# A change to a kernel

A Trainium2 kernel in Tile for eight cores. Each change is traced through the code before it is run; then its result is given, and at the end why.

## The inputs

From the reference program:

~~~python
kernel_name = 'mk_early_fusion_d1_tok_img256_r4_fdeaf4'
~~~

The reference program's inputs, by name, type and shape, before any split over the cores:

~~~text
x: bfloat16 [8, 64, 128, 64]
txt: bfloat16 [8, 32, 64]
L0_tok_W: bfloat16 [64, 1152]
L0_attn_w_qkv: bfloat16 [192, 64]
L0_attn_w_proj: bfloat16 [64, 64]
L0_attn_b_proj: bfloat16 [64]
L0_ffn_gate_w: bfloat16 [64, 8]
L0_ffn_gate_b: bfloat16 [8]
L0_ffn_W1: bfloat16 [8, 64, 128]
L0_ffn_b1: bfloat16 [8, 128]
L0_ffn_W2: bfloat16 [8, 128, 64]
L0_ffn_b2: bfloat16 [8, 64]
~~~

## The kernel

This version passes the check below.

~~~python
import numpy as np
import concourse.bass as bass
import concourse.tile as tile
from concourse import mybir
F32 = mybir.dt.float32
F16 = mybir.dt.float16
BF16 = mybir.dt.bfloat16
I32 = mybir.dt.int32
ALU = mybir.AluOpType
ACTF = mybir.ActivationFunctionType
AX = mybir.AxisListType
ENG = mybir.EngineType
SAFE = (74.0 / 64.0) ** 2
SHIFT = 0.125
def input_shard_spec():
    m = ("core_a", "core_b", "hbm")
    return {"x": (m, None, None, None), "txt": (m, None, None)}
def kernel(tc, ins, outs):
    nc = tc.nc
    x, txt = ins["x"], ins["txt"]
    out = outs[0]
    p = np.arange(16)[None, :]
    f = np.arange(9)[:, None]
    ang = 2 * np.pi * f * p / 16
    dft_np = np.concatenate([np.cos(ang) / 4, -np.sin(ang) / 4], 0).astype(np.float16)
    const_np = np.zeros((128, 324), np.float16)
    const_np[:, 0:128] = np.eye(128)
    const_np[0:64, 128:192] = const_np[0:64, 192:256] = np.eye(64) - 1.0 / 64
    const_np[64, 128:256] = 1.0 / (64 * SHIFT)
    const_np[0:64, 256:320] = np.kron(np.eye(4), np.ones((16, 16)))
    const_np[0:64, 320:324] = np.kron(np.eye(4), np.ones((16, 1)))
    c_dft = nc.inline_tensor(dft_np, name="c_dft")
    c_const = nc.inline_tensor(const_np, name="c_const")
    with (
        tc.sbuf_pool(name="const", bufs=1) as cp,
        tc.sbuf_pool(name="work", bufs=2) as wk,
        tc.sbuf_pool(name="pp", bufs=4) as ppool,
        tc.psum_pool(name="ps", bufs=2) as ps,
        tc.psum_pool(name="pm", bufs=3) as pm,
        tc.psum_pool(name="po", bufs=1) as po,
        tc.manual_schedule(engines={ENG.PE, ENG.Activation, ENG.DVE, ENG.SP}),
    ):
        eps = cp.tile([128, 1], F32, name="eps")
        nc.vector.memset(eps[:], 1e-5)
        warm = cp.tile([128, 1], F32, name="warm")
        nc.scalar.activation(warm[:], eps[:], ACTF.Sqrt)
        dft = cp.tile([18, 16], F16, name="dft")
        nc.sync.dma_start(out=dft[:], in_=c_dft[:, :])
        wf = cp.tile([18, 64, 64], BF16, name="wf")
        nc.sync.dma_start(out=wf[:], in_=ins["L0_tok_W"][:, :].rearrange("d (r c) -> r d c", r=18))
        wqkv = cp.tile([64, 3, 64], BF16, name="wqkv")
        tx = cp.tile([32, 64], BF16, name="tx")
        nc.gpsimd.dma_start(out=tx[:], in_=txt[0])
        xs = cp.tile([128, 17, 4, 64], BF16, name="xs")
        xv = x[0].rearrange("c (n h j) v -> h c n (j v)", n=16, h=2, j=4)
        xsf = xs[:].rearrange("p n j v -> p n (j v)")
        cst = cp.tile([128, 324], F16, name="cst")
        for lo, hi in ((0, 6), (6, 9), (9, 16)):
            if lo == 6:
                nc.sync.dma_start(out=cst[:], in_=c_const[:, :])
                nc.sync.dma_start(out=wqkv[:], in_=ins["L0_attn_w_qkv"][:, :].rearrange("(s r) c -> r s c", s=3))
            for h in range(2):
                nc.sync.dma_start(out=xsf[64 * h:64 * h + 64, lo:hi], in_=xv[h][:, lo:hi])
        ident = cst[:, 0:128]
        cen = cst[0:65, 128:256]
        hmask = cst[0:64, 256:320]
        hsel = cst[0:64, 320:324]
        w1r = cp.tile([65, 1032], BF16, name="w1r")
        nc.sync.dma_start(out=w1r[0:64, 0:1024].rearrange("k (e m) -> k e m", e=8), in_=ins["L0_ffn_W1"][:, :, :].rearrange("e k m -> k e m"))
        nc.sync.dma_start(out=w1r[64:65, 0:1024].rearrange("k (e m) -> k e m", e=8), in_=ins["L0_ffn_b1"][:, :].unsqueeze(0))
        nc.sync.dma_start(out=w1r[0:64, 1024:1032], in_=ins["L0_ffn_gate_w"][:, :])
        nc.sync.dma_start(out=w1r[64:65, 1024:1032], in_=ins["L0_ffn_gate_b"][:].unsqueeze(0))
        wpn = cp.tile([64, 64], BF16, name="wpn")
        nc.sync.dma_start(out=wpn[:], in_=ins["L0_attn_w_proj"][:, :])
        wpa = cp.tile([65, 64], BF16, name="wpa")
        nc.sync.dma_start(out=wpa[64:65, :], in_=ins["L0_attn_b_proj"][:].unsqueeze(0))
        w2 = cp.tile([128, 8, 64], BF16, name="w2")
        nc.sync.dma_start(out=w2[:], in_=ins["L0_ffn_W2"][:, :, :].rearrange("e k m -> k e m"))
        b2 = cp.tile([8, 64], BF16, name="b2")
        nc.sync.dma_start(out=b2[:], in_=ins["L0_ffn_b2"][:, :])
        wqT = cp.tile([64, 4, 32], BF16, name="wqT")
        wkT = cp.tile([64, 4, 32], BF16, name="wkT")
        nc.vector.memset(wqT[:], 0.0)
        nc.vector.memset(wkT[:], 0.0)
        vbd = cp.tile([128, 4, 17], F16, name="vbd")
        nc.vector.memset(vbd[:], 0.0)
        kbd = cp.tile([128, 4, 32], BF16, name="kbd")
        nc.vector.memset(kbd[:], 0.0)
        qbd = cp.tile([128, 4, 32], BF16, name="qbd")
        nc.vector.memset(qbd[:], 0.0)
        nmx = cp.tile([128, 1056], BF16, name="nmx")
        nc.vector.memset(nmx[:], 0.0)
        kone = cp.tile([128, 1], F32, name="kone")
        nc.vector.memset(kone[:], 0.0)
        for h in range(4):
            nc.vector.memset(kone[32 * h:32 * h + 1, :], 1.0)
        qm = cp.tile([128, 4, 1024], BF16, name="qm")
        nc.vector.memset(qm[:], 0.0)
        va = cp.tile([128, 8, 4, 17], F16, name="va")
        nc.gpsimd.memset(va[:, :, :, 16:17], 1.0)
        for h in range(4):
            nc.gpsimd.memset(vbd[32 * h:32 * h + 32, h, 16:17], 1.0)
        wvT = cp.tile([64, 64], BF16, name="wvT")
        for h in range(2):
            nc.gpsimd.tensor_copy(xs[64 * h:64 * h + 64, 16], xs[64:128, 15, 3:4, :].to_broadcast([64, 4, 64]))
        oT = cp.tile([65, 1056], F16, name="oT")
        identb = cp.tile([128, 128], BF16, name="identb")
        identf = cp.tile([128, 128], F32, name="identf")
        nc.gpsimd.tensor_copy(identf[:], ident)
        x2T = cp.tile([128, 1056], F16, name="x2T")
        w1c = cp.tile([128, 8, 128], F16, name="w1c")
        gwc = cp.tile([64, 8], F16, name="gwc")
        hnT = cp.tile([64, 1056], F16, name="hnT")
        q_sb = cp.tile([128, 1024], BF16, name="q_sb")
        k_sb = cp.tile([128, 1024], BF16, name="k_sb")
        h_sb = cp.tile([128, 9, 64], F32, name="h_sb")
        h1 = cp.tile([128, 9, 64], F32, name="h1")
        obs = {
            0: cp.tile([128, 5, 64], BF16, name="ob0"),
            1: cp.tile([128, 4, 64], BF16, name="ob1"),
        }
        wz = cp.tile([128, 512], BF16, name="wz")
        nc.gpsimd.memset(wz[:], 0.0)
        def warm_up(d, n):
            for _ in range(n):
                nc.tensor.matmul(d, lhsT=wz[:, 0:128], rhs=wz[:], start=True, stop=True)
        def keep_warm(n, tag):
            d = misc([128, 512], F32, "kw" + tag)
            warm_up(d[:], n)
        def misc(shape, dt, name):
            return pm.tile(shape, dt, tag="m", name=name)
        def wt_pool(shape, dt, name):
            return po.tile(shape, dt, tag="o", name=name)
        side = []
        def chain(*ops):
            for op in ops:
                op()
                if side:
                    side.pop(0)()
        def stats(src, n, tag, mv=None):
            P = src.shape[0]
            st = wk.tile([128, 4, 6], F32, name="st" + tag, tag="st")
            if mv is None:
                mv = wk.tile([128, 4, 2], F32, name="mv" + tag, tag="mv", bufs=4)
            chain(*[lambda i=i: nc.vector.bn_stats(st[:P, i, :], src[:, i, :]) for i in range(n)])
            chain(*[lambda i=i: nc.vector.bn_aggr(mv[:P, i, :], st[:P, i, :]) for i in range(n)])
            return mv
        def rstd_sqrt(mv, P, n, tag):
            v = wk.tile([128, 5], F32, name="v" + tag, tag="v")
            nc.scalar.activation(v[:P, :n], mv[:P, :n, 1], ACTF.Sqrt, bias=eps[:P])
            return v
        def rstd_recip(v, P, n, tag):
            y = wk.tile([128, 5], F32, name="y" + tag, tag="y", bufs=4)
            nc.vector.reciprocal(y[:P, :n], v[:P, :n])
            return y
        def rstd_act(mv, P, n, tag):
            return rstd_recip(rstd_sqrt(mv, P, n, tag), P, n, tag)
        def rstd_start(mv, P, n, tag):
            v = wk.tile([128, 5], F32, name="v" + tag, tag="v")
            y = wk.tile([128, 5], F32, name="y" + tag, tag="y", bufs=4)
            t = wk.tile([128, 5], F32, name="t" + tag, tag="t")
            ti = wk.tile([128, 5], I32, name="ti" + tag, tag="ti")
            chain(
                lambda: nc.vector.tensor_scalar(v[:P, :n], mv[:P, :n, 1], 1e-5, None, op0=ALU.add),
                lambda: nc.vector.tensor_scalar(ti[:P, :n], v[:P, :n].bitcast(I32), 1, None, op0=ALU.logical_shift_right),
                lambda: nc.vector.tensor_scalar(y[:P, :n].bitcast(I32), ti[:P, :n], -1.0, float(0x5F3759DF), op0=ALU.mult, op1=ALU.add),
            )
            if n == 2:
                nc.vector.tensor_scalar(v[:P, :n], v[:P, :n], -0.5, None, op0=ALU.mult)
            return y, v, t
        def rstd_step(yvt, P, n):
            y, v, t = yvt
            if n == 2:
                for i in range(2):
                    yi, vi = y[:P, i:i + 1], v[:P, i:i + 1]
                    nc.vector.scalar_tensor_tensor(t[:P, i:i + 1], yi, vi, yi, op0=ALU.mult, op1=ALU.mult)
                chain(
                    lambda: None,
                    lambda: nc.vector.scalar_tensor_tensor(y[:P, :n], t[:P, :n], 1.5, y[:P, :n], op0=ALU.add, op1=ALU.mult),
                )
                return
            chain(
                lambda: nc.vector.tensor_tensor(t[:P, :n], y[:P, :n], y[:P, :n], op=ALU.mult),
                lambda: nc.vector.scalar_tensor_tensor(t[:P, :n], t[:P, :n], -0.5, v[:P, :n], op0=ALU.mult, op1=ALU.mult),
                lambda: nc.vector.scalar_tensor_tensor(y[:P, :n], t[:P, :n], 1.5, y[:P, :n], op0=ALU.add, op1=ALU.mult),
            )
        def rstd_dve(mv, P, n, tag):
            yvt = rstd_start(mv, P, n, tag)
            rstd_step(yvt, P, n)
            rstd_step(yvt, P, n)
            return yvt[0]
        def apply(src, dst, mv, y, i0, n, pool_from=None):
            P = src.shape[0]
            for i in range(n):
                d, sr = dst[:, i], src[:, i, :]
                if len(d.shape) == 3:
                    sr = sr.unsqueeze(1).to_broadcast([P, 2, 64])
                eng = nc.gpsimd if pool_from is not None and i >= pool_from else nc.vector
                eng.tensor_scalar(d, sr, mv[:P, i0 + i, 0:1], y[:P, i0 + i:i0 + i + 1], op0=ALU.subtract, op1=ALU.mult)
        def transposes(src, n, tag, pool=None):
            P = src.shape[0]
            tp = (pool or misc)([64, 512], F16, "tp" + tag)
            for i in range(n):
                nc.tensor.transpose(tp[:, i * P:(i + 1) * P], src[:, i, :], ident[0:P, 0:P])
            return tp
        M = cp.tile([128, 2, 2, 2, 4, 16], F16, name="M")
        Mv = M[:].rearrange("p g t b j d -> p b j g d t")
        wd = cp.tile([64, 2, 64], BF16, name="wd")
        gr = wt_pool([64, 2, 64], F32, "gr")
        for g in range(2):
            mp = misc([128, 16, 16], F32, f"mp{g}")
            for dd in range(16):
                d = 32 * g + 2 * dd
                nc.tensor.matmul(mp[:, dd, :], lhsT=wf[:, d:d + 2, :].rearrange("r a c -> r (a c)"), rhs=dft[:], start=True, stop=True)
            if g == 1:
                nc.vector.tensor_copy(identb[:], ident)
                wt = ps.tile([64, 4, 64], BF16, tag="s", name="wt")
                for s in range(3):
                    nc.tensor.transpose(wt[:, s, :], wqkv[:, s, :], identb[0:64, 0:64])
            mpv = mp[:].rearrange("p d (b h j) -> p h b j d", b=2, h=2, j=4)
            for d2 in range(2):
                for h in range(2):
                    src = mpv[64 * d2:64 * d2 + 64, h]
                    dst = M[64 * h:64 * h + 64, g, d2]
                    if g == 0:
                        nc.vector.tensor_copy(dst, src)
                    else:
                        nc.scalar.copy(dst, src)
            if g == 1:
                nc.vector.tensor_scalar(wd[:, 0, :], wt[:, 0, :], 0.25, None, op0=ALU.mult)
                nc.vector.tensor_copy(wd[:, 1, :], wt[:, 1, :])
        nc.vector.tensor_scalar(wqT[:, :, 1:17], wt[:, 0, :].rearrange("p (h d) -> p h d", h=4), 0.25, None, op0=ALU.mult)
        nc.vector.tensor_copy(wkT[:, :, 1:17], wt[:, 1, :].rearrange("p (h d) -> p h d", h=4))
        wq2 = wqT[:].rearrange("p h d -> p (h d)")
        wk2 = wkT[:].rearrange("p h d -> p (h d)")
        nc.vector.tensor_copy(wvT[:], wt[:, 2, :])
        hself = cp.tile([64, 4], F32, name="hself")
        nc.gpsimd.tensor_copy(hself[:], hsel)
        nc.vector.tensor_copy(h_sb[0:32, 8, :], tx[:])
        mvt = stats(h_sb[0:32, 8:9, :], 1, "t")
        mv01 = wk.tile([128, 4, 2], F32, name="mvf01", tag="mv", bufs=4)
        hnt = wk.tile([32, 1, 64], F16, name="hnt", tag="hnt")
        def tokens(tiles, hp, t0=0):
            for t, i in enumerate(tiles, t0):
                k = 0
                for b in range(2):
                    for j in range(4):
                        for a in range(2):
                            n = 8 * (i // 4) + 4 * a + i % 4
                            nc.tensor.matmul(hp[64 * a:64 * a + 64, t, :], lhsT=xs[:, n + b, j, :], rhs=Mv[:, b, j], start=(k == 0), stop=(k == 7))
                        k += 1
        hpa = misc([128, 2, 64], F32, "hpa")
        tokens((0,), hpa)
        for i in range(2):
            nc.tensor.matmul(gr[:, i, :], lhsT=wd[:, i, :], rhs=wd[:, i, :], start=True, stop=True)
        gk = cp.tile([64, 64], F32, name="gk")
        nc.vector.tensor_tensor(gk[:], gr[:, 1, :], hmask, op=ALU.mult)
        nc.vector.tensor_tensor(gk[:], gr[:, 0, :], gk[:], op=ALU.mult)
        rs = cp.tile([64, 1], F32, name="rs")
        nc.vector.tensor_reduce(rs[:], gk[:], axis=AX.X, op=ALU.add)
        tokens((1,), hpa, 1)
        hpb = misc([128, 2, 64], F32, "hpb")
        tokens((2,), hpb)
        tokens((3,), hpb, 1)
        fs = wt_pool([1, 4], F32, "fs")
        nc.tensor.matmul(fs[:], lhsT=rs[:], rhs=hself[:], start=True, stop=True)
        tpk = ps.tile([128, 2, 512], F32, tag="s", name="tpk")
        kw = tpk[:, 1, :]
        warm_up(kw, 1)
        hp23 = wt_pool([128, 4, 64], F32, "hp23")
        tokens(range(4, 8), hp23)
        stats(hpa[:], 2, "f0", mv01[:, 0:2])
        yt = rstd_act(mvt, 32, 1, "t")
        fm = cp.tile([1, 1], F32, name="fm")
        nc.vector.tensor_reduce(fm[:], fs[:], axis=AX.X, op=ALU.max)
        flag = cp.tile([1, 1], I32, name="flag")
        nc.vector.tensor_scalar(flag[:], fm[:], SAFE, None, op0=ALU.is_gt)
        stats(hpb[:], 2, "f1", mv01[:, 2:4])
        vt01 = rstd_sqrt(mv01, 128, 4, "f01")
        nc.scalar.activation(warm[:], eps[:], ACTF.Exp)
        apply(h_sb[0:32, 8:9, :], hnt[:], mvt, yt, 0, 1)
        y01 = rstd_recip(vt01, 128, 4, "f01")
        hn01 = wk.tile([128, 4, 64], F16, name="hn01", tag="hn")
        apply(hpa[:], hn01[:, 0:2, :], mv01, y01, 0, 2)
        apply(hpb[:], hn01[:, 2:4, :], mv01, y01, 2, 2)
        mv23 = stats(hp23[:], 4, "f23")
        def front_T(c, hn):
            tp = transposes(hn, 2, f"f{c}")
            nc.vector.tensor_copy(hnT[:, 256 * c:256 * c + 256], tp[:, 0:256])
        def front_qk(c):
            cols = slice(256 * c, 256 * c + 256)
            kp = misc([128, 256], F32, f"kp{c}")
            qp = ps.tile([128, 256], F32, tag="s", name="qp0") if c == 0 else misc([128, 256], F32, f"qp{c}")
            nc.tensor.matmul(kp[:], lhsT=wk2, rhs=hnT[:, cols], start=True, stop=True)
            nc.tensor.matmul(qp[:], lhsT=wq2, rhs=hnT[:, cols], start=True, stop=True)
            return kp, qp
        def front_k(c, kq):
            cols = slice(256 * c, 256 * c + 256)
            if c == 0:
                nc.scalar.activation(k_sb[:, cols], kq[0][:], ACTF.Identity, bias=kone[:])
            else:
                nc.vector.tensor_scalar(k_sb[:, cols], kq[0][:], kone[:], None, op0=ALU.add)
        def front_q(c, kq):
            cols = slice(256 * c, 256 * c + 256)
            if c == 0:
                nc.vector.tensor_copy(q_sb[:, cols], kq[1][:])
            else:
                nc.vector.tensor_tensor(q_sb[:, cols], kq[1][:], nmx[:, cols], op=ALU.add)
            eng = nc.vector if c < 2 else nc.gpsimd
            for h in range(4):
                r = slice(32 * h, 32 * h + 32)
                eng.tensor_copy(qm[r, h, cols], q_sb[r, cols])
        tpx = [ps.tile([64, 512], F16, tag="s", name="tpx0")[:], tpk[0:64, 0, :].bitcast(F16)]
        for t in range(4):
            if t % 2 == 0:
                warm_up(kw, 1)
            if t == 2:
                unsafe = nc.values_load(flag[0:1, 0:1], engines=(ENG.PE, ENG.DVE), min_val=0, max_val=1)
            nc.tensor.transpose(tpx[t // 2][:, 128 * (t % 2):128 * (t % 2) + 128], hn01[:, t, :], ident)
        nc.tensor.transpose(tpx[1][:, 256:288], hnt[:, 0, :], ident[0:32, 0:32])
        nc.scalar.copy(hnT[:, 0:256], tpx[0][:, 0:256])
        kq0 = front_qk(0)
        front_k(0, kq0)
        front_q(0, kq0)
        nc.vector.tensor_copy(hnT[:, 256:512], tpx[1][:, 0:256])
        nc.vector.tensor_copy(hnT[:, 1024:1056], tpx[1][:, 256:288])
        nc.scalar.copy(h_sb[:, 0:2, :], hpa[:])
        nc.scalar.copy(h_sb[:, 2:4, :], hpb[:])
        nc.scalar.copy(h_sb[:, 4:8, :], hp23[:])
        def row_maxima():
            def sm(shape, dt, name):
                return ps.tile(shape, dt, tag="s", name=name)
            hnB = cp.tile([64, 1056], F16, name="hnB")
            qB = cp.tile([128, 1056], BF16, name="qB")
            kB = cp.tile([128, 1056], BF16, name="kB")
            hb = cp.tile([128, 4, 64], F16, name="hbB")
            for c in range(2):
                hc = h_sb[:, 4 * c:4 * c + 4, :]
                mv = stats(hc, 4, f"B{c}")
                y = rstd_dve(mv, 128, 4, f"B{c}")
                apply(hc, hb[:], mv, y, 0, 4)
                tp = transposes(hb[:], 4, f"B{c}", sm)
                nc.vector.tensor_copy(hnB[:, 512 * c:512 * c + 512], tp[:])
            nc.vector.tensor_copy(hnB[:, 1024:1056], hnT[:, 1024:1056])
            for lo in (0, 352, 704):
                qk = ps.tile([128, 2, 512], F32, tag="s", name=f"qkB{lo}")
                nc.tensor.matmul(qk[:, 0, 0:352], lhsT=wq2, rhs=hnB[:, lo:lo + 352], start=True, stop=True)
                nc.tensor.matmul(qk[:, 1, 0:352], lhsT=wk2, rhs=hnB[:, lo:lo + 352], start=True, stop=True)
                nc.vector.tensor_copy(qB[:, lo:lo + 352], qk[:, 0, 0:352])
                nc.vector.tensor_copy(kB[:, lo:lo + 352], qk[:, 1, 0:352])
            nm = cp.tile([128, 4, 32], BF16, name="nmB")
            nc.vector.memset(nm[:], 0.0)
            ma = cp.tile([128, 2], F32, name="maB")
            for t in range(9):
                P = 32 if t == 8 else 128
                for h in range(4):
                    r = slice(32 * h, 32 * h + 32)
                    lq = qB[r, 128 * t:128 * t + P]
                    s = ps.tile([128, 2, 512], F32, tag="s", name=f"sB{t}_{h}")
                    for j in range(2):
                        nc.tensor.matmul(s[0:P, j, :], lhsT=lq, rhs=kB[r, 512 * j:512 * j + 512], start=True, stop=True)
                    s2 = sm([128, 32], F32, f"sxB{t}_{h}")
                    nc.tensor.matmul(s2[0:P], lhsT=lq, rhs=kB[r, 1024:1056], start=True, stop=True)
                    nc.vector.tensor_reduce(ma[0:P, 0:1], s[0:P].rearrange("p a b -> p (a b)"), axis=AX.X, op=ALU.max)
                    nc.vector.tensor_reduce(ma[0:P, 1:2], s2[0:P], axis=AX.X, op=ALU.max)
                    nc.vector.tensor_tensor(ma[0:P, 0:1], ma[0:P, 0:1], ma[0:P, 1:2], op=ALU.max)
                    nc.vector.tensor_scalar(nm[0:P, h, 0:1], ma[0:P, 0:1], -1.0, None, op0=ALU.mult)
                nt = sm([128, 128], BF16, f"ntB{t}")
                nc.tensor.transpose(nt[:, 0:P], nm[0:P].rearrange("p h d -> p (h d)"), identb[0:P, 0:P])
                nc.vector.tensor_copy(nmx[:, 128 * t:128 * t + P], nt[:, 0:P])
            for h in range(4):
                nc.vector.tensor_copy(qm[32 * h:32 * h + 1, h, 0:256], nmx[32 * h:32 * h + 1, 0:256])
                nc.vector.tensor_copy(q_sb[32 * h:32 * h + 1, 0:256], nmx[32 * h:32 * h + 1, 0:256])
        with tc.If(unsafe > 0, preferred_fallthrough_block=False):
            row_maxima()
        yvt23 = rstd_start(mv23, 128, 4, "f23")
        rstd_step(yvt23, 128, 4)
        nc.gpsimd.memset(oT[64:65, :], 1.0)
        nc.gpsimd.memset(obs[0][:, 4, :], 0.0)
        def front_v(c):
            vp = misc([128, 2, 64], F32, f"vp{c}")
            for t in range(2):
                nc.tensor.matmul(vp[:, t, :], lhsT=hnT[:, 256 * c + 128 * t:256 * c + 128 * t + 128], rhs=wvT[:], start=True, stop=True)
            nc.vector.tensor_copy(va[:, 2 * c:2 * c + 2, :, 0:16], vp[:].rearrange("p t (h d) -> p t h d", h=4))
        kbd2 = kbd[:].rearrange("p h d -> p (h d)")
        qbd2 = qbd[:].rearrange("p h d -> p (h d)")
        def front_text():
            qk_t = misc([128, 128], F32, "qk_t")
            tcols = hnT[:, 1024:1056]
            nc.tensor.matmul(qk_t[:, 0:32], lhsT=wq2, rhs=tcols, start=True, stop=True)
            nc.tensor.matmul(qk_t[:, 32:64], lhsT=wk2, rhs=tcols, start=True, stop=True)
            for h in range(4):
                r = slice(32 * h, 32 * h + 32)
                nc.tensor.matmul(qk_t[r, 64:80], lhsT=tcols, rhs=wvT[:, 16 * h:16 * h + 16], start=True, stop=True)
            for h in range(4):
                r = slice(32 * h, 32 * h + 32)
                nc.vector.tensor_tensor(qbd[r, h, :], qk_t[r, 0:32], nmx[r, 1024:1056], op=ALU.add)
                nc.vector.tensor_scalar(kbd[r, h, :], qk_t[r, 32:64], kone[r], None, op0=ALU.add)
                nc.vector.tensor_copy(vbd[r, h, 0:16], qk_t[r, 64:80])
        def gen_front23():
            rstd_step(yvt23, 128, 4)
            hn = wk.tile([128, 4, 64], F16, name="hn23", tag="hn")
            apply(h_sb[:, 4:8, :], hn[:], mv23, yvt23[0], 0, 4)
            yield 2
            for c in (2, 3):
                front_T(c, hn[:, 2 * c - 4:2 * c - 2, :])
                yield 1
                kq = front_qk(c)
                front_k(c, kq)
                front_q(c, kq)
                yield 1
                front_v(c)
                yield 1
            front_text()
            yield 1
            wp = misc([64, 64], BF16, "wp")
            nc.tensor.transpose(wp[:], wpn[:], identb[0:64, 0:64])
            nc.vector.tensor_copy(wpa[0:64, :], wp[:])
            yield 1
            for j in range(2):
                we = misc([128, 512], F32, f"we{j}")
                nc.tensor.matmul(we[:], lhsT=cen, rhs=w1r[:, 512 * j:512 * j + 512], start=True, stop=True)
                nc.vector.tensor_copy(w1c[:, 4 * j:4 * j + 4, :].rearrange("p e m -> p (e m)"), we[:])
                yield 1
            wg = misc([128, 8], F32, "wg")
            nc.tensor.matmul(wg[:], lhsT=cen, rhs=w1r[:, 1024:1032], start=True, stop=True)
            nc.vector.tensor_copy(gwc[:], wg[0:64, :])
        T0 = {0: 0, 2: 4, 3: 6, 1: 8}
        NT = {0: 4, 2: 2, 3: 2, 1: 1}
        COL = {0: 0, 2: 512, 3: 768, 1: 1024}
        o_ps = {}
        started = set()
        def av(c, idx, lhsT, rhs):
            if c not in o_ps:
                o_ps[c] = misc([128, 1, 4, 17], F32, "o1") if c == 1 else po.tile([128, 4, 4, 17], F32, tag="o", name=f"o{c}")
            nc.tensor.matmul(o_ps[c][idx], lhsT=lhsT, rhs=rhs, start=c not in started, stop=False, skip_group_check=True)
            started.add(c)
        PACKED = {(0, 0, 3, 1), (0, 0, 5, 0), (2, 4, 0, 1), (2, 4, 4, 0), (3, 6, 2, 0)}
        class Unit:
            def __init__(self, c, qt, nq, kts, hp):
                self.a = (c, qt, nq, kts, hp)
            def S(self):
                c, qt, nq, kts, hp = self.a
                w = 128 * nq
                self.s = ps.tile([128, 2, 512], F32, tag="s", name=f"s{c}_{qt}_{kts[0]}_{hp}")
                for ki, kt in enumerate(kts):
                    for j in range(2):
                        h, keys, cols = 2 * hp + j, slice(128 * kt, 128 * kt + 128), slice(128 * qt, 128 * qt + w)
                        if (c, qt, kts[0], hp) in PACKED:
                            r = slice(32 * h, 32 * h + 32)
                            lhsT, rhs = k_sb[r, keys], q_sb[r, cols]
                        else:
                            lhsT, rhs = k_sb[:, keys], qm[:, h, cols]
                        nc.tensor.matmul(self.s[:, j, w * ki:w * ki + w], lhsT=lhsT, rhs=rhs, start=True, stop=True)
            def E(self):
                c, qt, nq, kts, hp = self.a
                self.p = ppool.tile([128, 2, 512], BF16, tag="pt", name=f"p{c}_{qt}_{kts[0]}_{hp}")
                nc.scalar.activation(self.p[:], self.s[:], ACTF.Exp)
            def AV(self):
                c, qt, nq, kts, hp = self.a
                w = 128 * nq
                for j in range(2):
                    h = 2 * hp + j
                    for ki, kt in enumerate(kts):
                        for t in range(nq):
                            av(c, np.s_[:, qt + t - T0[c], h, :], self.p[:, j, w * ki + 128 * t:w * ki + 128 * t + 128], va[:, kt, h, :])
        class TextKeys:
            def __init__(self, c):
                self.c = c
            def S(self):
                c = self.c
                w = 128 * NT[c]
                self.s = misc([128, 512], F32, f"sx{c}")
                nc.tensor.matmul(self.s[:, 0:w], lhsT=kbd2, rhs=q_sb[:, COL[c]:COL[c] + w], start=True, stop=True)
            def E(self):
                w = 128 * NT[self.c]
                self.p = ppool.tile([128, 512], BF16, tag="pt", name=f"px{self.c}")
                nc.scalar.activation(self.p[:, 0:w], self.s[:, 0:w], ACTF.Exp)
            def AV(self):
                for t in range(NT[self.c]):
                    av(self.c, np.s_[:, t, :, :], self.p[:, 128 * t:128 * t + 128], vbd[:])
        class TextQueries:
            def S(self):
                self.s = ps.tile([128, 8, 128], F32, tag="s", name="st")
                for kt in range(8):
                    nc.tensor.matmul(self.s[:, kt, :], lhsT=k_sb[:, 128 * kt:128 * kt + 128], rhs=qbd2, start=True, stop=True)
                self.s2 = misc([128, 128], F32, "stt")
                nc.tensor.matmul(self.s2[:], lhsT=kbd2, rhs=qbd2, start=True, stop=True)
            def E(self):
                self.p = ppool.tile([128, 8, 128], BF16, tag="pt", name="ptx")
                nc.scalar.activation(self.p[:], self.s[:], ACTF.Exp)
                self.p2 = ppool.tile([128, 128], BF16, tag="ptt", name="ptt", bufs=1)
                nc.scalar.activation(self.p2[:], self.s2[:], ACTF.Exp)
            def AV(self, heads=(0,)):
                for h in heads:
                    for kt in range(8):
                        av(1, np.s_[0:32, 0, h, :], self.p[:, kt, 32 * h:32 * h + 32], va[:, kt, h, :])
                    av(1, np.s_[0:32, 0, h, :], self.p2[:, 32 * h:32 * h + 32], vbd[:, h, :])
        cws, cwTs, cwBs = {}, {}, {}
        mvs = {k: cp.tile([128, n, 2], F32, name=f"mv_{k}") for k, n in ((0, 5), (2, 2), (3, 2))}
        zs = {k: cp.tile([128, n, 8], F32, name=f"z_{k}") for k, n in ((0, 5), (2, 2), (3, 2))}
        mks = {k: cp.tile([128, n, 8], F32, name=f"mk_{k}") for k, n in ((0, 5), (2, 2), (3, 2))}
        nc.gpsimd.memset(mvs[0][:], 1.0)
        nc.gpsimd.memset(zs[0][:], 0.0)
        nc.gpsimd.memset(mks[0][:], 0.0)
        WAIT = {0: (2, 1, 2, 1, 1, 2, 1, 2, 3), 2: (2, 1, 1, 1, 2, 1, 1, 1, 1), 3: (1,) * 9}
        cw_dram = {(c, t): nc.dram_tensor(f"cw_dram{c}_{t}", [8, w], F16) for c, t, w in ((1, 0, 32), (0, 0, 128), (0, 2, 128))}
        def post_head(on, mv, h1c, parts):
            for c, n, P, i0 in parts:
                rc = wk.tile([128, 16], F32, name=f"rc{c}", tag="rc")
                ov = o_ps[c][0:P, 0:n].rearrange("p t h d -> p (t h) d")
                nc.vector.reciprocal(rc[0:P, 0:4 * n], ov[:, :, 16])
                nc.vector.tensor_tensor(
                    on[0:P, i0:i0 + n].rearrange("p t (h d) -> p (t h) d", h=4), ov[:, :, 0:16],
                    rc[0:P, 0:4 * n].unsqueeze(2).to_broadcast([P, 4 * n, 16]), op=ALU.mult)
            yield
            for c, n, P, i0 in parts:
                tp = transposes(on[0:P, i0:i0 + n], n, f"o{c}")
                nc.vector.tensor_copy(oT[0:64, COL[c]:COL[c] + n * P], tp[:, 0:n * P])
            yield
            for c, n, P, i0 in parts:
                pj = misc([128, 4, 64], F32, f"pj{c}")
                for t in range(n):
                    nc.tensor.matmul(pj[0:P, t, :], lhsT=oT[:, COL[c] + P * t:COL[c] + P * t + P], rhs=wpa[:], start=True, stop=True)
                h1c[c] = h1[0:P, T0[c]:T0[c] + n, :]
                chain(lambda: nc.vector.tensor_tensor(h1c[c], pj[0:P, 0:n, :], h_sb[0:P, T0[c]:T0[c] + n, :], op=ALU.add))
                stats(h1c[c], n, f"p{c}", mv[0:P, i0:i0 + n])
            yield
        def post_text():
            on = wk.tile([128, 5, 64], F16, name="ont", tag="on")
            for _ in post_head(on, mvs[0], {}, [(1, 1, 32, 4)]):
                yield 1
        def post(k):
            parts = [(0, 4, 128, 0), (1, 1, 32, 4)] if k == 0 else [(k, 2, 128, 0)]
            N = 5 if k == 0 else 2
            W = WAIT[k]
            mv, z, mk = mvs[k], zs[k], mks[k]
            h1c, xns, gs = {}, {}, {}
            on = wk.tile([128, 5, 64], F16, name=f"on{k}", tag="on")
            head = post_head(on, mv, h1c, parts[:1])
            for n in range(3):
                next(head)
                yield W[n]
            if k == 0:
                h1c[1] = h1[0:32, 8:9, :]
            yvt = rstd_start(mv, 128, N, f"p{k}")
            rstd_step(yvt, 128, N)
            yield W[3]
            rstd_step(yvt, 128, N)
            y = yvt[0]
            yield W[4]
            for c, n, P, i0 in parts:
                xns[c] = wk.tile([128, n, 2, 64], F16, name=f"xn{c}", tag=f"xn{n}")
                apply(h1c[c], xns[c][0:P], mv, y, i0, n, {1: 0}.get(c))
            yield W[5]
            for c, n, P, i0 in parts:
                col = COL[c]
                tx2 = misc([128, 512], F16, f"tx{c}")
                for i in range(n):
                    nc.tensor.transpose(tx2[:, i * P:(i + 1) * P], xns[c][0:P, i].rearrange("p a d -> p (a d)"), ident[0:P, 0:P])
                nc.vector.tensor_scalar(x2T[:, col:col + n * P], tx2[:, 0:n * P], SHIFT, None, op0=ALU.add)
            yield W[6]
            for c, n, P, i0 in parts:
                g = misc([128, 4, 8], F32, f"g{c}")
                for t in range(n):
                    nc.tensor.matmul(g[0:P, t, :], lhsT=x2T[0:64, COL[c] + P * t:COL[c] + P * t + P], rhs=gwc[:], start=True, stop=True)
                m8 = wk.tile([128, 4, 8], F32, name=f"m8{c}", tag="m8")
                for t in range(n):
                    nc.vector.max(m8[0:P, t, :], g[0:P, t, :])
                nc.vector.tensor_tensor(z[0:P, i0:i0 + n], g[0:P, 0:n], m8[0:P, 0:n, 0:1].to_broadcast([P, n, 8]), op=ALU.subtract)
                nc.vector.tensor_tensor(mk[0:P, i0:i0 + n], g[0:P, 0:n], m8[0:P, 0:n, 1:2].to_broadcast([P, n, 8]), op=ALU.is_ge)
            yield W[7]
            th = wk.tile([128, 5, 8], F32, name=f"th{k}", tag="th")[:, 0:N]
            nc.scalar.activation(th, z[:], ACTF.Tanh, scale=0.5)
            dn = wk.tile([128, 5, 8], F32, name=f"dn{k}", tag="dn")[:, 0:N]
            sm = wk.tile([128, 5], F32, name=f"sm{k}", tag="sm")[:, 0:N]
            cw = cp.tile([128, N, 8], F16, name=f"cw{k}")
            ops = [
                lambda: nc.vector.tensor_scalar(dn, th, -1.0, 1.0, op0=ALU.mult, op1=ALU.add),
                lambda: nc.vector.reciprocal(dn, dn),
                lambda: nc.vector.scalar_tensor_tensor(th, th, 1.0, dn, op0=ALU.add, op1=ALU.mult),
                lambda: nc.vector.tensor_reduce(sm, th, axis=AX.X, op=ALU.add),
                lambda: nc.vector.reciprocal(sm, sm),
                lambda: nc.vector.tensor_tensor(th, th, mk[:], op=ALU.mult),
                lambda: nc.vector.tensor_tensor(cw[:], th, sm.unsqueeze(2).to_broadcast([128, N, 8]), op=ALU.mult),
            ]
            side.extend(ops)
            for c, n, P, i0 in parts:
                cws[c] = cw[:, i0:i0 + n]
            yield W[8]
            while side and k != 2:
                side.pop(0)()
            for c, n, P, i0 in parts:
                ct = misc([8, 512], F16, f"ct{c}")
                for t in range(n):
                    nc.tensor.transpose(ct[:, P * t:P * t + P], cws[c][0:P, t, :], ident[0:P, 0:P])
                cwT = cp.tile([8, 512], F16, name=f"cwT{c}")
                if k == 2:
                    yield 1
                (nc.scalar.copy if k else nc.vector.tensor_copy)(cwT[:, 0:n * P], ct[:, 0:n * P])
                cwTs[c] = cwT
                if k == 0:
                    for t in range(0, n, 2):
                        nc.sync.dma_start(out=cw_dram[c, t][:, :], in_=cwT[:, P * t:P * t + P])
            if k == 0:
                for (c, t), cd in cw_dram.items():
                    cwB = cp.tile([128, 8, cd.shape[1]], F16, name=f"cwB{c}_{t}")
                    nc.sync.dma_start(out=cwB[:], in_=cd[:, :].unsqueeze(0).to_broadcast([128, 8, cd.shape[1]]))
                    cwBs[c, t] = cwB
        accs = {}
        started = set()
        class Moe:
            def __init__(self, c, t):
                self.c, self.t, self.P, self.n = c, t, (32 if c == 1 else 128), f"{c}_{t}"
            def up(self):
                P, c0 = self.P, COL[self.c] + self.P * self.t
                self.s = ps.tile([128, 2, 4, 128], F32, tag="s", name="m" + self.n)
                for e in range(8):
                    j = e % 2
                    nc.tensor.matmul(self.s[:, j, e // 2, 0:P], lhsT=w1c[64 * j:64 * j + 64, e, :], rhs=x2T[64 * j:64 * j + 64, c0:c0 + P], start=True, stop=True)
            def gelu(self):
                P = self.P
                self.hid = wk.tile([128, 2, 4, 128], BF16, name="hid" + self.n, tag="hid", bufs=9)
                nc.scalar.activation(self.hid[:, :, :, 0:P], self.s[:, :, :, 0:P], ACTF.Gelu)
            def down(self, es=slice(0, 8)):
                P = self.P
                self.y = misc([128, 8, 64], F32, "y" + self.n)
                for e in range(8)[es]:
                    nc.tensor.matmul(self.y[0:P, e, :], lhsT=self.hid[:, e % 2, e // 2, 0:P], rhs=w2[:, e, :], start=True, stop=True)
            def scale(self, es=slice(0, 8)):
                P = self.P
                self.ys = wk.tile([128, 8, 64], BF16, name="ys" + self.n, tag="ys", bufs=5)
                cw = cws[self.c][0:P, self.t, es]
                nc.vector.tensor_tensor(self.ys[0:P, es], self.y[0:P, es], cw.unsqueeze(2).to_broadcast([P, cw.shape[1], 64]), op=ALU.mult)
            def start_acc(self):
                P, g = self.P, int(self.c > 1)
                if g not in accs:
                    accs[g] = ps.tile([128, 4, 64], F32, tag="s", name="acc1")
                self.a = accs[g][:, 4 if self.c == 1 else T0[self.c] + self.t - 4 * g, :]
            def add(self, lhsT, rhs):
                g = int(self.c > 1)
                nc.tensor.matmul(self.a[0:self.P], lhsT=lhsT, rhs=rhs, start=g == 1 and 1 not in started, stop=False, skip_group_check=True)
                started.add(g)
            def bias(self):
                P = self.P
                self.add(cwTs[self.c][:, P * self.t:P * self.t + P], b2[:])
            def acc(self, es=slice(0, 8)):
                P = self.P
                self.start_acc()
                for e in range(8)[es]:
                    self.add(identb[0:P, 0:P], self.ys[0:P, e, :])
            def pool_scale(self, js=(0, 1)):
                P = self.P
                self.hs = wk.tile([128, 2, 4, 128], BF16, name="hs" + self.n, tag="hs", bufs=3)
                cw = cwBs[self.c, self.t][:].rearrange("p (m j) q -> p j m q", j=2)
                for j in js:
                    nc.gpsimd.tensor_tensor(self.hs[:, j, :, 0:P], self.hid[:, j, :, 0:P], cw[:, j], op=ALU.mult)
            def direct(self, es=slice(0, 8)):
                P = self.P
                self.start_acc()
                for e in range(8)[es]:
                    self.add(self.hs[:, e % 2, e // 2, 0:P], w2[:, e, :])
        def residual():
            accs[0] = wt_pool([128, 5, 64], F32, "acc0")
            nc.tensor.matmul(accs[0][:, 0:4, :], lhsT=identf[:], rhs=h1[:, 0:4, :], start=True, stop=False, skip_group_check=True)
            nc.tensor.matmul(accs[0][0:32, 4, :], lhsT=identf[0:32, 0:32], rhs=h1[0:32, 8, :], start=False, stop=False, skip_group_check=True)
        def fin(g):
            if g == 0:
                nc.scalar.copy(obs[0][:, 0:4, :], accs[0][:, 0:4, :])
                nc.scalar.copy(obs[0][0:32, 4, :], accs[0][0:32, 4, :])
            else:
                for r in (slice(0, 3), slice(3, 4)):
                    nc.vector.tensor_tensor(obs[1][:, r], accs[1][:, r], h1[:, 4:8][:, r], op=ALU.add)
        ov = out[:, 0:1024, :].rearrange("r (v s a t) d -> s a v r (t d)", v=64, s=2, a=2, t=4)
        every = (cp.tile([128, 8, 320], BF16, name="every0"), cp.tile([128, 8, 256], BF16, name="every1"))
        def ship(g):
            with tc.collective(replica_groups=[list(range(8))], shared_outs=[every[g][:]], sems=1) as cc:
                (recv,) = cc.sems
                inc = cc.remote_dma_broadcast_einops(every[g][:], obs[g][:].rearrange("p t d -> p (t d)"), remote_sem=recv, repeat="R p f -> S p R f")
                cc.wait_inc(recv, inc, acquire=[every[g][:]])
        def store(g):
            for a in range(2):
                nc.sync.dma_start(out=ov[g][a], in_=every[g][64 * a:64 * a + 64, :, 0:256])
            if g == 0:
                nc.sync.dma_start(out=out[:, 1024:1056, :].rearrange("r p d -> p r d"), in_=every[0][0:32, :, 256:320])
        units = []
        for kts in ((0, 1),):
            units += [Unit(0, 0, 2, kts, 0), Unit(0, 0, 2, kts, 1), Unit(0, 2, 2, kts, 0), Unit(0, 2, 2, kts, 1)]
        for kt in range(2, 8):
            if kt == 7:
                units += [TextKeys(0), TextQueries()]
            units += [Unit(0, 0, 4, (kt,), 0), Unit(0, 0, 4, (kt,), 1)]
        e1 = len(units)
        units += [Unit(2, 4, 2, (0, 1), 0), Unit(2, 4, 2, (0, 1), 1)]
        for k in range(2, 8, 2):
            units += [Unit(2, 4, 2, (k, k + 1), 0), Unit(2, 4, 2, (k, k + 1), 1)]
        units += [TextKeys(2)]
        e2 = len(units)
        units += [Unit(3, 6, 2, (0, 1), 0), Unit(3, 6, 2, (0, 1), 1)]
        for k in range(2, 8, 2):
            units += [Unit(3, 6, 2, (k, k + 1), 0), Unit(3, 6, 2, (k, k + 1), 1)]
        units += [TextKeys(3)]
        fill = []
        def text_rest(unit):
            for h in range(1, 4):
                unit.AV((h,))
                yield 1
        def advance():
            for e in list(fill):
                e[1] -= 1
                if e[1] <= 0:
                    w = next(e[0], None)
                    if w is None:
                        fill.remove(e)
                    else:
                        e[1] = w
        units[0].S()
        kq1 = front_qk(1)
        units[0].E()
        front_q(1, kq1)
        units[1].S()
        units[1].E()
        front_v(0)
        units[2].S()
        front_k(1, kq1)
        front_v(1)
        units[0].AV()
        fill.append([gen_front23(), 0])
        nu = len(units)
        for u in range(2, nu):
            if u + 1 < nu:
                units[u + 1].S()
            units[u].E()
            if u + 1 == nu:
                kws = ps.tile([128, 2, 512], F32, tag="s", name="kws")
                warm_up(kws[:, 0, :], 1)
            units[u - 1].AV()
            if u in (e2 + 1, e2 + 5, e2 + 7):
                fill.reverse()
            for k, e in ((0, e1), (2, e2)):
                if u == e:
                    fill.insert(0, [post(k), 0])
                    if k == 0:
                        fill.insert(0, [post_text(), 2])
            if isinstance(units[u - 1], TextQueries):
                fill.append([text_rest(units[u - 1]), 1])
            if u + 1 < nu:
                advance()
        T = [Moe(1, 0), Moe(0, 0), Moe(0, 1), Moe(0, 2), Moe(0, 3), Moe(2, 0), Moe(2, 1), Moe(3, 0), Moe(3, 1)]
        p3 = post(3)
        p2 = fill.pop()[0]
        assert not fill
        def drain_side():
            while side:
                side.pop(0)()
        even, odd = slice(0, 8, 2), slice(1, 8, 2)
        units[-1].AV()
        warm_up(kws[:, 1, :], 2)
        next(p3)
        next(p2)
        T[0].up()
        next(p3)
        T[1].up()
        next(p2)
        T[0].gelu()
        T[0].pool_scale()
        next(p3)
        T[2].up()
        T[1].gelu()
        T[1].pool_scale()
        residual()
        next(p2)
        T[3].up()
        T[2].gelu()
        keep_warm(1, "b")
        next(p3)
        T[2].down()
        T[4].up()
        T[3].gelu()
        T[3].pool_scale((0,))
        next(p3)
        T[5].up()
        T[4].gelu()
        for t in range(5):
            T[t].start_acc()
            T[t].bias()
        T[6].up()
        T[5].gelu()
        next(p3)
        T[2].scale()
        next(p3)
        T[3].down(odd)
        T[0].direct()
        T[3].scale(odd)
        drain_side()
        next(p3)
        T[7].up()
        T[6].gelu()
        T[4].down()
        T[4].scale()
        T[5].down()
        T[8].up()
        next(p3)
        T[7].gelu()
        T[2].acc()
        T[6].down()
        side.pop(0)()
        T[5].scale()
        side.pop(0)()
        side.pop(0)()
        T[6].scale()
        drain_side()
        T[3].acc(odd)
        T[1].direct()
        T[4].acc()
        T[3].direct(even)
        T[8].gelu()
        fin(0)
        ship(0)
        T[7].down()
        T[7].scale()
        T[8].down()
        next(p2)
        next(p2, None)
        T[5].acc()
        T[6].acc()
        T[8].scale()
        for t in range(5, 7):
            T[t].bias()
        next(p3, None)
        T[7].acc()
        T[7].bias()
        T[8].start_acc()
        T[8].bias()
        T[8].acc()
        fin(1)
        ship(1)
        store(0)
        store(1)
~~~

## The check

Each version is built for the chip and then run in the instruction-level simulator with its race detector on. The run must end, and the outputs must be finite and agree with the reference within bounds. A version can fail by a data race, a semaphore race, a deadlock, NaN or inf, wrong values, a read of memory that it has not written, or a refusal by the build. The simulator fills memory that was never written with NaN and refuses most reads of bytes that still belong to an earlier tile. Tile gives a tile its slot at its first write; tiles of one tag take their slots in the order in which the code first writes them, while other ready work may be reordered; a deadlock over slots is found when the kernel is built.

## Change 1, to the kernel above

~~~diff
--- before.py
+++ after.py
@@ -608,7 +608,7 @@
                     nc.sync.dma_start(out=cwB[:], in_=cd[:, :].unsqueeze(0).to_broadcast([128, 8, cd.shape[1]]))
                     cwBs[c, t] = cwB
         accs = {}
-        started = set()
+        started = {0}
         class Moe:
             def __init__(self, c, t):
                 self.c, self.t, self.P, self.n = c, t, (32 if c == 1 else 128), f"{c}_{t}"
@@ -627,9 +627,9 @@
                 self.y = misc([128, 8, 64], F32, "y" + self.n)
                 for e in range(8)[es]:
                     nc.tensor.matmul(self.y[0:P, e, :], lhsT=self.hid[:, e % 2, e // 2, 0:P], rhs=w2[:, e, :], start=True, stop=True)
-            def scale(self, es=slice(0, 8)):
+            def scale(self, es=slice(0, 8), ys=None):
                 P = self.P
-                self.ys = wk.tile([128, 8, 64], BF16, name="ys" + self.n, tag="ys", bufs=5)
+                self.ys = ys if ys is not None else wk.tile([128, 8, 64], BF16, name="ys" + self.n, tag="ys", bufs=5)
                 cw = cws[self.c][0:P, self.t, es]
                 nc.vector.tensor_tensor(self.ys[0:P, es], self.y[0:P, es], cw.unsqueeze(2).to_broadcast([P, cw.shape[1], 64]), op=ALU.mult)
             def start_acc(self):
@@ -639,7 +639,7 @@
                 self.a = accs[g][:, 4 if self.c == 1 else T0[self.c] + self.t - 4 * g, :]
             def add(self, lhsT, rhs):
                 g = int(self.c > 1)
-                nc.tensor.matmul(self.a[0:self.P], lhsT=lhsT, rhs=rhs, start=g == 1 and 1 not in started, stop=False, skip_group_check=True)
+                nc.tensor.matmul(self.a[0:self.P], lhsT=lhsT, rhs=rhs, start=g not in started, stop=False, skip_group_check=True)
                 started.add(g)
             def bias(self):
                 P = self.P
@@ -660,6 +660,13 @@
                 self.start_acc()
                 for e in range(8)[es]:
                     self.add(self.hs[:, e % 2, e // 2, 0:P], w2[:, e, :])
+        def acc_pair(a, b, ys):
+            a.start_acc()
+            g, ia, ib = int(a.c > 1), T0[a.c] + a.t, T0[b.c] + b.t
+            out2 = accs[g][:, ia - 4 * g:ib - 4 * g + 1:ib - ia, :]
+            for e in range(8):
+                nc.tensor.matmul(out2, lhsT=identb[:], rhs=ys[:, :, e, :], start=g not in started, stop=False, skip_group_check=True)
+                started.add(g)
         def residual():
             accs[0] = wt_pool([128, 5, 64], F32, "acc0")
             nc.tensor.matmul(accs[0][:, 0:4, :], lhsT=identf[:], rhs=h1[:, 0:4, :], start=True, stop=False, skip_group_check=True)
@@ -754,26 +761,27 @@
             while side:
                 side.pop(0)()
         even, odd = slice(0, 8, 2), slice(1, 8, 2)
+        ysp = [cp.tile([128, 2, 8, 64], BF16, name=f"ysp{g}") for g in range(2)]
         units[-1].AV()
         warm_up(kws[:, 1, :], 2)
         next(p3)
         next(p2)
         T[0].up()
+        T[1].up()
         next(p3)
-        T[1].up()
-        next(p2)
         T[0].gelu()
         T[0].pool_scale()
         next(p3)
+        next(p2)
         T[2].up()
         T[1].gelu()
         T[1].pool_scale()
         residual()
-        next(p2)
+        next(p3)
         T[3].up()
         T[2].gelu()
+        next(p2)
         keep_warm(1, "b")
-        next(p3)
         T[2].down()
         T[4].up()
         T[3].gelu()
@@ -787,7 +795,9 @@
         T[6].up()
         T[5].gelu()
         next(p3)
-        T[2].scale()
+        T[2].scale(ys=ysp[0][:, 0])
+        side.pop(0)()
+        side.pop(0)()
         next(p3)
         T[3].down(odd)
         T[0].direct()
@@ -797,22 +807,21 @@
         T[7].up()
         T[6].gelu()
         T[4].down()
-        T[4].scale()
+        T[4].scale(ys=ysp[0][:, 1])
         T[5].down()
         T[8].up()
         next(p3)
         T[7].gelu()
-        T[2].acc()
+        T[3].acc(odd)
         T[6].down()
         side.pop(0)()
-        T[5].scale()
+        T[5].scale(ys=ysp[1][:, 0])
         side.pop(0)()
         side.pop(0)()
-        T[6].scale()
+        T[6].scale(ys=ysp[1][:, 1])
         drain_side()
-        T[3].acc(odd)
         T[1].direct()
-        T[4].acc()
+        acc_pair(T[2], T[4], ysp[0])
         T[3].direct(even)
         T[8].gelu()
         fin(0)
@@ -822,8 +831,8 @@
         T[8].down()
         next(p2)
         next(p2, None)
-        T[5].acc()
-        T[6].acc()
+        acc_pair(T[5], T[6], ysp[1])
+        T[6].start_acc()
         T[8].scale()
         for t in range(5, 7):
             T[t].bias()
~~~

### Trace

1. The diff, hunk by hunk.
   - `started = set()` before `class Moe` becomes `started = {0}`.
   - `scale` gains an optional `ys` destination.
   - `add` takes `start=g not in started`.
   - `acc_pair` is new: one matmul per expert into two 64-column blocks of an `accs` bank.
   - `ysp` is two [128, 2, 8, 64] BF16 tiles, 2048 bytes per partition each.
   - The tail moves `T[1].up()`, several `next(p2)`/`next(p3)` calls, two side pops and `T[3].acc(odd)`.
   - T2, T4, T5 and T6 scale into `ysp`, and `acc_pair` replaces their `acc`. `T[6].start_acc()` is added.

2. Pipeline stages. `WAIT[2] = (2, 1, 1, 1, 2, 1, 1, 1, 1)`, and from `u == e2` the loop makes eight advances. These run p2 stages s0 to s5. The three early `next(p2)` calls then run s6 (transposes), s7 (gate) and s8 (Tanh, `side.extend(ops)`), the same number as before. p3 still has nine calls before its final one, so gates and bias precede their uses.

3. Could the two new `side.pop(0)()` calls meet an empty list? p2's s8 puts in seven ops, now after p3's fourth call. p3's fifth call is one `rstd_step` with n == 2, whose chain has two ops, leaving 5. The sixth call, `apply`, pops none. Two pops leave 3 and `drain_side()` empties the list. p3 refills it with seven at its ninth call: one pop, two pops, drain. No pop meets an empty list, and p2's `cw` is complete before `T[5].scale`.

4. Slots. `T[0].up()` and `T[1].up()` fill both `s` slots, and `T[0].gelu()` still precedes `T[2].up()`. The `m` order is p2's `tx2`, p3's `tp`, `pj3`, p2's `g2`, `kwb`, `y2`. Each has its reader emitted before three newer tiles need its slot. `y2` is read by `T[2].scale` before `T[3].down(odd)` and `T[4].down`. No cycle over slots appears.

5. `ysp` and `acc_pair`. `T[2].scale(ys=ysp[0][:, 0])` writes [128, 8, 64], and `T[4]` writes index 1, both before `acc_pair(T[2], T[4], ysp[0])`. There ia = 1 and ib = 3, so `out2` is `accs[0][:, 1:4:2, :]`, [128, 2, 64], matching `ys[:, :, e, :]`. For T5/T6, ia = 4 and ib = 5, so `accs[1][:, 0:2:1, :]`. Each is 128 columns within one bank, with BF16 operands. Every byte read has been written; growth is 4 KiB in all. `T[3].acc(odd)` reads only the odd slices that `T[3].scale(odd)` wrote.

6. Who else uses the name `started`? `av` has `start=c not in started` and `started.add(c)`. Both assignments are in `kernel`, so `av` and `Moe.add` share one variable, looked up when called. The second assignment is executed before `units = []`, and the first `units[0].AV()` comes later still. Every `av` call therefore uses the second set.

7. Group 1 of the accumulators first. TextQueries and text work call `av(1, ...)`, which adds 1, so `acc1`'s first matmul has start False in both versions. Do stale bits matter? `acc1` follows an `m` tile in its `s` slot. The last even-expert `up` there, e = 6, has start True, clears the bank's bits and sets columns 384 to 511. `acc1` uses columns 0 to 255, whose bits are clear, so e = 0 of `acc_pair` overwrites and the others add. T7 and T8 likewise overwrite first. This holds by bit state. Group 0 begins in `residual` with an explicit start True, so `add` with start False remains right.

8. Now c = 0 in `av`. Before the change the set was empty at `units[0].AV()`, so the first matmul into `o0` had start True and cleared the bank. Now 0 is already in the set and every `av(0, ...)` matmul has start False. c = 1, 2 and 3 still start True.

9. What bits does `o0` meet? `o0` is [128, 4, 4, 17] F32, 272 columns, in pool `po` with bufs=1 and tag `o`. The previous tile of that tag is `hp23`, [128, 4, 64]. `tokens(range(4, 8), hp23)` runs t = 0 to 3 with `start=(k == 0)`. For t = 3, both halves clear the bank bits of their two quadrants, then set columns 192 to 255 in them. The Trainium skill's PSUM page says a start matmul clears the bits over the whole bank but not the data, and that a matmul without it adds wherever the bit is set. ScalarE's copy of `hp23` leaves the bits alone.

10. By columns: 0 to 191 and 256 to 271 have clear bits, so the first `av` overwrites there. Columns 192 to 255 have set bits. In `o0`, a query tile is 68 columns, so t = 2, h = 3 begins at 187 and t = 3 at 204. The set range covers t = 2, h = 3 from d = 5, then all of h = 0, 1, 2 of t = 3 and d = 0 of h = 3. `Unit(0, 2, 2, (0, 1), 0)` and its hp = 1 partner are the first writers there. Their matmuls add to bytes that hold `hp23`'s token 7 values and have not been written for `o0`. No memset or other start write lies between.

11. How large is the numerical effect? Stale values of token scale join sums of exponentials over 1056 keys. After division by the denominator the error is about a thousandth of a token value, if tokens are near unit scale. That is small beside the BF16 steps, so a bounds comparison alone might not notice. The accumulation is nevertheless a read of bytes of an earlier tile in the same slot, which the stated check refuses. Whether the checker counts an accumulating output as a read is not printed.

12. Weighing. Stage order, side pops, slots and the paired accumulation all close. The one fault is the shared name: seeding it with 0 removes the clearing start of `o0`, and 64 columns accumulate onto `hp23`. This holds on every schedule. The forecast is a refusal for use of another tile's bytes; the chief doubt is that the checker ignores accumulation and the small error stays inside the bounds.

Verdict before the run: it reads memory that it has not written, or goes out of bounds (chance of passing: 36 in 100).

### Result

The version read memory that it had not written, or went out of bounds.

~~~text
concourse.bass_interp.WorkerFailure: Worker process crashed during simulation: 1 (exit code 1), 2 (exit code 1), 3 (exit code 1), 4 (exit code 1), 5 (exit code 1), 6 (exit code 1), 7 (exit code 1), 8 (exit code 1)
Worker 1 raised RuntimeError: Attempt to read data for psum tensor o0_985 (id: 106) accessed memory that's potentially conflicting with
- hp23_334 (line 133, id: 9)
(The other workers' errors are in this exception's `raised`, and on stderr.)
~~~

## Trying a fix

Steps 8 to 10 found this fault. The message's `o0_985` is `av`'s tile for c = 0; `hp23_334` is the tile that `tokens(range(4, 8), hp23)` left in the same one-slot tag `o`. The accumulator group in `{0}` and query group 0 need separate sets, for `av` and for `add` with `acc_pair`.

~~~diff
--- before.py
+++ after.py
@@ -609,5 +609,5 @@
                     cwBs[c, t] = cwB
         accs = {}
-        started = {0}
+        acc_started = {0}
         class Moe:
             def __init__(self, c, t):
@@ -640,6 +640,6 @@
             def add(self, lhsT, rhs):
                 g = int(self.c > 1)
-                nc.tensor.matmul(self.a[0:self.P], lhsT=lhsT, rhs=rhs, start=g not in started, stop=False, skip_group_check=True)
-                started.add(g)
+                nc.tensor.matmul(self.a[0:self.P], lhsT=lhsT, rhs=rhs, start=g not in acc_started, stop=False, skip_group_check=True)
+                acc_started.add(g)
             def bias(self):
                 P = self.P
@@ -666,6 +666,6 @@
             out2 = accs[g][:, ia - 4 * g:ib - 4 * g + 1:ib - ia, :]
             for e in range(8):
-                nc.tensor.matmul(out2, lhsT=identb[:], rhs=ys[:, :, e, :], start=g not in started, stop=False, skip_group_check=True)
-                started.add(g)
+                nc.tensor.matmul(out2, lhsT=identb[:], rhs=ys[:, :, e, :], start=g not in acc_started, stop=False, skip_group_check=True)
+                acc_started.add(g)
         def residual():
             accs[0] = wt_pool([128, 5, 64], F32, "acc0")
~~~

The first `av` matmul into each `o_ps` tile now has start True. `accs[0]` still starts in `residual`. The first write to `accs[1]`, e = 0 of `acc_pair(T[5], T[6], ysp[1])`, also has start True; it comes before anything else in that bank, so no sum is lost. No tile, slot or order changes. The remaining risk is a fault in the reordered tail or the strided paired output, which the stopped run never reached. Chance of passing: 90 in 100.

The patched version passed the check.

The run bears out the cause: with separate sets the check passes, and the paired outputs and the reordered tail go through it too; the patched version was not run on a chip. The patch cures the fault: `o0` opens with a clearing start again. It gives up no part of the change and adds no wait. The start that `accs[1]` gains was not tested alone. No other printed place needs mending.

## Why change 1 failed

The deciding rule is the PSUM page's: a matmul without the first flag adds wherever the bit is set. Before the change, the set that `av` met at `units[0].AV()` was empty, so the first matmul of c = 0 cleared the bits left in the slot. By that rule a chip would also add stale token values to the attention sums and denominators, without an error; the size of the change was not run.

The trace in hindsight. The trace's forecast was right. Steps 6, 8, 9 and 10 decided it.

Step 2 holds: nine units follow e2 and the last trip skips `advance()`, so u = e2 to nu - 2 makes eight calls, and with `WAIT[2]` they run s0 to s5 of `post(2)`, which enters at e2. Step 1 is wrong in one detail: it says that the tail moves two side pops, but the two pops after `T[2].scale` are added, as step 3 has it. Step 4 is wrong in one detail too: it gives each listed `m` tile a reader, but nothing reads `kwb`, which `keep_warm` only writes. That leaves its conclusion on slots as it is.

The result settles step 11's doubt. The message names no instruction, but for `o0` the patched version changes only the start of the first matmul, so the access that the checker counted as a read was an accumulating `av` matmul. Step 11's "about a thousandth" was a guess, not run.

To carry over. When a change seeds or rewrites a set that decides a matmul's start flag, list every closure that uses that name and check which assignment is live when each runs; a PSUM group that loses its start adds to the slot's earlier tile where its bits are set.
